# A change to a kernel

A Trainium2 kernel in raw Bass. Each change is traced through the code before it is run; then its result is given, and at the end why.

## The inputs

The reference program's inputs, by name, type and shape:

~~~text
x: float32 [512, 512]
src: int32 [16896]
dst: int32 [16896]
edge_type_2: int32 [16896]
L0_gnn_Wq: float32 [512, 512]
L0_gnn_bq: float32 [512]
L0_gnn_Wk: float32 [512, 512]
L0_gnn_bk: float32 [512]
L0_gnn_Wv: float32 [512, 512]
L0_gnn_bv: float32 [512]
L0_gnn_Wo: float32 [512, 512]
L0_gnn_bo: float32 [512]
L0_gnn_W1: float32 [512, 1024]
L0_gnn_b1: float32 [1024]
L0_gnn_W2: float32 [1024, 512]
L0_gnn_b2: float32 [512]
L0_gnn_g1: float32 [512]
L0_gnn_be1: float32 [512]
L0_gnn_g2: float32 [512]
L0_gnn_be2: float32 [512]
L1_gnn_lin_W: float32 [512, 512]
L1_gnn_lin_b: float32 [512]
L1_gnn_lin_a: float32 [512]
L1_gnn_conv_W1: float32 [2, 512, 512]
L1_gnn_conv_b1: float32 [2, 512]
L1_gnn_conv_a: float32 [2]
L1_gnn_conv_W2: float32 [2, 512, 512]
L1_gnn_conv_b2: float32 [2, 512]
L1_gnn_bn_gamma: float32 [2, 512]
L1_gnn_bn_beta: float32 [2, 512]
L2_gnn_W: float32 [512, 512]
L2_gnn_b: float32 [512]
L3_gnn_basis1: float32 [30, 512, 512]
L3_gnn_att1: float32 [2, 30]
L3_gnn_gate_w1: float32 [2, 512, 1]
L3_gnn_root1: float32 [512, 512]
L3_gnn_bias1: float32 [512]
L3_gnn_basis2: float32 [30, 512, 512]
L3_gnn_att2: float32 [2, 30]
L3_gnn_gate_w2: float32 [2, 512, 1]
L3_gnn_root2: float32 [512, 512]
L3_gnn_bias2: float32 [512]
~~~

## The kernel

This version passes the check below. Parts that the changes do not touch are left out, as marked.

~~~python
from contextlib import ExitStack
import concourse.bass as bass
import numpy as np
from concourse import mybir
F32 = mybir.dt.float32
F32R = mybir.dt.float32r
BF16 = mybir.dt.bfloat16
F16 = mybir.dt.float16
I32 = mybir.dt.int32
ALU = mybir.AluOpType
ACT = mybir.ActivationFunctionType
P = 128
N = 512
D = 512
C = D // P
HEADS = 8
HD = D // HEADS
# ... lines 18 to 34 left out
RELS = 2
KB = C * BASES
Q = RELS * C
COLT = 4
UNITS = P // COLT
# ... lines 40 to 44 left out
STEP_UNITS = 3
LATE = 1
ATTENTION_BATCHES = (EARLY_UNITS + GAP_UNITS + 2 * C * STEP_UNITS) // BATCH
WEIGHTS = ("q", "k", "v", "o", "f1a", "f1b", "f2a", "f2b", "lin",
           "c1_0", "c2_0", "c1_1", "c2_1", "gcn", "root1", "root2")
PLACE = {"q": 0, "k": 1, "v": 2, "o": 3, "f1a": "hT", "f1b": "landing", "f2a": "hT", "f2b": 0, "lin": 1,
         "c1_0": "landing", "c2_0": "hT", "c1_1": "landing", "c2_1": "hT", "gcn": "landing", "root1": 2,
# ... lines 52 to 58 stand in the diff
             "c2_0": ("ff2_psum", C), "c1_1": ("weight_parts", 4 * C),
             "c2_1": ("weight_parts", 5 * C), "gcn": ("weight_parts", 6 * C),
             "root1": ("c2_1_psum", C), "root2": ("c2_1_psum", C)}
T_ORDER = ("h1T", "hT2", "agg0", "agg1", "agg2")
ROWS = ("bv", "bo", "g1", "be1", "b2", "g2", "be2", "lin_b", "lin_a", "gcn_b", "bias1", "bias2")
RSLOTS = 5
COLS = {}
for _name, _n in (("bq", C), ("bk", C), ("b1", 2 * C), ("c1b", 2 * C), ("c2b", 2 * C), ("gam", 2 * C),
                  ("bet", 2 * C), ("gw1", RELS * C), ("gw2", RELS * C)):
    COLS[_name] = sum(n for _, n in COLS.values()), _n
NCOLS = sum(n for _, n in COLS.values())
def build(nc, x, src, dst, etype, weights, rows, cols, alphas, att, basis, scratch, out):
    with ExitStack() as ctx:
# ... lines 72 to 74 left out
        def sem(name):
            if name not in names:
                names[name] = ctx.enter_context(nc.semaphore(name))
            return names[name]
        bank = [ctx.enter_context(nc.psum_tensor(f"bank{i}", [P, N], F32)) for i in range(4)]
        sbank = ctx.enter_context(nc.psum_tensor("sbank", [P, HEADS, N // 2], F32))
        bank += [sbank[:, 2 * i:2 * i + 2, :].rearrange("p a n -> p (a n)") for i in range(4)]
        def places(*uses):
            made = []
            for use in uses[:-1]:
                with ExitStack() as early:
                    made += [early.enter_context(nc.sbuf_tensor(*t)) for t in use]
            return made + [ctx.enter_context(nc.sbuf_tensor(*t)) for t in uses[-1]]
        xr = sb("xr", [P, C, D])
        hr = sb("hr", [P, C, D])
        hT = sb("hT", [P, C, D])
        qkw, hT_hi, hT_lo = places(
            [("qkw", [P, 2 * C, D], F32)], [("hT_hi", [P, C, D], F32R), ("hT_lo", [P, C, D], F32R)])
        no_edge, row_sum, sum_tmp, adj, adjT_r = places(
            [("no_edge", [P, C, N], BF16), ("row_sum", [P, 2, N // 2], F32), ("sum_tmp", [P, 2, N // 2], F32)],
# ... lines 95 to 125 stand in the diff
        colsb = sb("colsb", [P, NCOLS])
        alph = sb("alph", [P, 2])
        ident = sb("ident", [P, P])
        never = sb("never", [P, P], BF16)
        bq8 = sb("bq8", [P, C])
        stat = sb("stat", [P, 8, C, 12])
        gcn_s = sb("gcn_s", [P, C, 8])
        gate = sb("gate", [P, 2, C, RELS])
# ... lines 134 to 139 left out
        hot_s = cnt[:, :, :, :].rearrange("p r c n -> p (r c n)").bitcast(BF16).rearrange("p (r n) -> p r n", r=HOT)
        hot_d = adjT[:, 0:2, :].rearrange("p a n -> p (a n)").bitcast(BF16).rearrange("p (r n) -> p r n", r=HOT)
        packed = adjT[:, 3, :].bitcast(I32)
        digits = s01[:, :, :].bitcast(I32)
# ... lines 144 to 146 left out
        def row(name):
            return rring[:, ROWS.index(name) % RSLOTS, :]
        def weight(name):
            slot = PLACE[name]
            if slot in ("hT", "landing"):
                return (hT if slot == "hT" else landing)[:, :, :]
            return (wring01, wring23)[slot // 2][:, slot % 2, :, :]
# ... lines 154 to 159 stand in the diff
            eng.wait_ge(sem(f"row_slot{i % RSLOTS}_loaded"), 16 * (i // RSLOTS + 1))
        def need_weight(eng, name):
            place = [w for w in WEIGHTS if PLACE[w] == PLACE[name]]
            eng.wait_ge(sem(f"weight_{PLACE[name]}_loaded"), 16 * (place.index(name) + 1))
        def unit_bank(b):
            return bank[6 if b == 0 else 2 + b % 2 if b < ATTENTION_BATCHES + LATE else 6 + (b + LATE) % 2]
        def place_of(h):
            return 4 * (h // 4) + 2 * (h % 2) + h % 4 // 2
        def probs_of(it):
            return s01[:, (it % 2) * C:(it % 2 + 1) * C, :].rearrange("p c (a n) -> p (c a) n", a=2)
        def st(use, c, a, b=None):
            return stat[:, use, c, a:(a + 1 if b is None else b)]
        def norms(use, c):
            return 2 * C + 2 * c + use - 1 if use in (2, 3) else use * C + c + 1
        def blk(t, c):
            return slice(c * t, (c + 1) * t)
        with nc.Block() as block:
            @block.sync
            def _(sp):
                for i, e in enumerate((src, dst, etype)):
                    sp.dma_start(edge_i[:, i, :], e).then_inc(sem("edges_loaded"), 16)
# ... lines 181 to 185 left out
                for layer in range(2):
                    for c in range(C):
                        for r in range(RELS):
                            q = r * C + c
                            sp.dma_start(attw[c * BASES:(c + 1) * BASES, layer, 0, q:q + 1],
                                         att[layer, r, :].rearrange("(b a) -> b a", a=1)).then_inc(
                                             sem("att_loaded"), 16)
                for n in range(2 * UNITS + BATCH):
# ... lines 194 to 200 left out
                    if n % BATCH == BATCH - 1 and n >= 2 * BATCH - 1:
# ... lines 202 to 204 left out
                        for j in range(COLT):
                            at = j * UNITS + g * BATCH
                            sp.dma_start(scratch[layer, at:at + BATCH, :, :].rearrange("g q o -> (g q) o"),
                                         stage[32 * j:32 * j + 32, b % SLOTS, :]).then_inc(
                                             sem(f"w_stored{b % SLOTS}"), 16)
                for c in range(C):
                    sp.wait_ge(sem("rel1_out_sum"), c + 1)
                    sp.dma_start(out[:, c, :], hr[:, c, :]).then_inc(sem("out_stored"), 16)
                sp.wait_ge(sem("out_stored"), 16 * C)
            @block.gpsimd
            def _(pool):
                pool.memset(attw[:, :, :, :], 0.0).then_inc(sem("att_zero"), 1)
# ... lines 217 to 224 left out
                for i in range(4):
                    pool.dma_start(weight(WEIGHTS[i]), weights[i]).then_inc(sem(f"weight_{i}_loaded"), 16)
                pool.wait_ge(sem("att_loaded"), 16 * 2 * Q)
                for g in range(1, BATCH):
                    pool.tensor_copy(attw[0:KB, :, g, blk(Q, g)], attw[0:KB, :, 0, 0:Q]).then_inc(
# ... lines 230 to 233 left out
                def load_weight(name):
# ... lines 235 to 237 left out
                    pool.dma_start(weight(name), weights[i]).then_inc(sem(f"weight_{PLACE[name]}_loaded"), 16)
# ... lines 239 to 243 left out
                def load_w(layer):
                    for slot in range(SLOTS):
                        pool.wait_ge(sem(f"w_stored{slot}"), stored(slot, (layer + 1) * BATCHES))
                    if layer:
                        pool.wait_ge(sem("w_lo"), RELS)
# ... lines 249 to 269 left out
            def _(act):
                def root(use, c):
# ... lines 272 to 278 left out
                def turn(done, dest, c, base=4):
                    act.wait_ge(sem(done + "_psum"), c + 1)
                    act.copy(dest[:, :, blk(P, c)],
                             bank[base + c % 2][:, :].rearrange("p (f n) -> p f n", f=C)).then_inc(
                                 sem("T_hi" if done in T_ORDER else done), 1)
                def split_weight(name):
                    need_weight(act, name)
                    act.wait_ge(sem(PARTS[name][1]), PARTS[name][2])
                    if name == "c1_0":
                        act.wait_ge(sem("weight_parts"), 3 * C)
                    for k in range(C):
                        act.copy(weight_parts(name)[0][:, k, :], weight(name)[:, k, :]).then_inc(
                            sem("weight_hi"), 1)
                def take(done, dest, c, bias=0.0, func=ACT.Identity, b=None):
                    act.wait_ge(sem(done + "_psum"), c + 1)
# ... lines 294 to 296 left out
                def stage_units(n):
                    for u in (next(unit) for _ in range(n)):
# ... lines 299 to 304 left out
                        act.copy(stage[:, b % SLOTS, :], unit_bank(b)[:, :]).then_inc(
# ... lines 306 to 333 left out
                for n in range(ECH):
                    if on_act(n):
# ... lines 336 to 341 left out
                        act.activation(hot_d[:, n % HOT, :], distance[:, i % 2, :], ACT.Relu,
                                       scale=minus_w[:, n:n + 1], bias=weight_f[:, n:n + 1]).then_inc(
# ... lines 344 to 358 left out
                def invert(it):
# ... lines 360 to 362 left out
                    act.activation(row_sum[:, 1, :], row_sum[:, 1, :], ACT.Exp, scale=-1.0).then_inc(
                        sem("row_inverse"), 1)
                def take_scores(it):
                    act.wait_ge(sem("scores_psum"), 4 * it + 2)
                    act.copy(softmax_tmp[:, :, :], sbank[:, 0:4, :]).then_inc(sem("scores"), 1)
# ... lines 368 to 410 left out
                def batch_norm(l, c):
                    act.wait_ge(sem(f"bnb{l}"), c + 1)
                    act.activation(s1[:, c, :], s1[:, c, :], ACT.Relu, scale=st(4 + l, c, 10),
                                   bias=st(4 + l, c, 11)).then_inc(sem(f"bn{l}"), 1)
                def x3_hi(c):
                    act.wait_ge(sem("x3_psum"), c + 1)
                    act.copy(x_hi[:, :, blk(P, c)],
                             bank[4 + c % 2][:, :].rearrange("p (f n) -> p f n", f=C)).then_inc(sem("x3_hi"), 1)
                for c in range(C):
# ... lines 420 to 422 left out
                    act.copy(hT_hi[:, c, :], bank[C + c][:, :]).then_inc(sem("T_hi"), 1)
                split_weight("c2_0")
                for l in range(2):
# ... lines 426 to 429 left out
                    split_weight("gcn" if l else "c1_1")
                    take(f"c2_{l}", s1[:, 0, :], 0, col("c2b", l * C))
                    take(f"c2_{l}", s1[:, 1, :], 1, col("c2b", l * C + 1))
                    root(4 + l, 0)
                    root(4 + l, 1)
                    take(f"c2_{l}", s1[:, 2, :], 2, col("c2b", l * C + 2))
                    batch_norm(l, 0)
                    root(4 + l, 2)
                    batch_norm(l, 1)
                    take(f"c2_{l}", s1[:, 3, :], 3, col("c2b", l * C + 3))
                    if l == 0:
                        batch_norm(0, 2)
                        root(4, 3)
# ... lines 443 to 452 left out
                        split_weight("c2_1")
                        stage_units(2)
                    else:
                        batch_norm(1, 2)
                        root(5, 3)
# ... lines 458 to 462 left out
                root(6, 0)
                for c in range(C):
                    if c + 1 < C:
                        root(6, c + 1)
                    act.wait_ge(sem("gcn_nb"), c + 1)
                    act.activation(hr[:, c, :], xr[:, c, :], ACT.Relu, scale=gcn_s[:, c, 3:4],
                                   bias=gcn_s[:, c, 4:5]).then_inc(sem("h_gcn"), 1)
                    act.wait_ge(sem("h_gcn"), c + 1)
                    act.copy(x_hi[:, c, :], hr[:, c, :]).then_inc(sem("h_gcn_hi"), 1)
                    if c == 0:
# ... lines 473 to 500 stand in the diff
                                   bias=st(7, c, 10)).then_inc(sem("h_rel0"), 1)
# ... lines 502 to 538 stand in the diff
                def step(ins):
                    steps[0] += 1
                    ins.then_inc(sem("dve_step"), 1)
                    return steps[0]
                def after(n):
                    dve.wait_ge(sem("dve_step"), n)
                dve.wait_ge(sem("edges_loaded"), 48)
                dve.tensor_copy(src_f, edge_i[:, 0, :]).then_inc(sem("edge_step"), 1)
                dve.tensor_scalar(dst_part[:, 0, :], edge_i[:, 1, :], P - 1, None, ALU.bitwise_and).then_inc(
                    sem("edge_step"), 1)
                dve.tensor_scalar(dst_part[:, 1, :], edge_i[:, 1, :], P.bit_length() - 1, None,
                                  ALU.logical_shift_right).then_inc(sem("edge_step"), 1)
                dve.tensor_scalar(rel1, edge_i[:, 2, :], 0.0, None, ALU.not_equal).then_inc(sem("edge_step"), 1)
                dve.wait_ge(sem("edge_step"), 4)
                dve.tensor_copy(dst_lo, dst_part[:, 0, :]).then_inc(sem("edge_step"), 1)
                dve.scalar_tensor_tensor(field, rel1, float(C), dst_part[:, 1, :], ALU.mult, ALU.add).then_inc(
                    sem("edge_step"), 1)
                dve.wait_ge(sem("edge_step"), 6)
                dve.tensor_scalar(edge_w[:, :], field, -FBITS * 2.0 ** 23, 127 * 2.0 ** 23, ALU.mult,
# ... lines 558 to 579 left out
                def take_v(c):
# ... lines 581 to 583 left out
                    dve.tensor_tensor(vr[:, c, :], bank[c][:, :], row("bv"), ALU.add).then_inc(sem("v"), 1)
# ... lines 585 to 593 left out
                def plus_bo(c):
# ... lines 595 to 597 left out
                    dve.tensor_tensor(hr[:, c, :], hr[:, c, :], row("bo"), ALU.add).then_inc(sem("h_plus_bo"), 1)
# ... lines 599 to 629 left out
                NH = N // 2
# ... lines 631 to 645 left out
                with dve.If(fits < 1):
# ... lines 647 to 649 left out
                    dve.tensor_copy(dst_f, edge_i[:, 1, :]).then_inc(sem("slow_step"), 1)
                    for r in range(RELS):
# ... lines 652 to 661 left out
                        for c in range(C):
                            dve.tensor_copy(cnt[:, r, c, :], bank[c][:, :]).then_inc(sem("slow_copied"), 1)
                    dve.wait_ge(sem("slow_copied"), RELS * C)
                    for c in range(C):
                        find_no_edge(cnt[:, 0, c, :], cnt[:, 1, c, :], c, "slow_step")
                    dve.wait_ge(sem("slow_counted"), RELS + 4)
                    dve.tensor_copy(tmp[:, :, :], sbank[:, 0:4, :]).then_inc(sem("slow_step"), 1)
                    dve.wait_ge(sem("slow_step"), 1 + RELS + C + 1)
                    dve.tensor_tensor(tmp[:, :, :], tmp[:, :, :], sbank[:, 4:8, :], ALU.max).then_inc(
                        sem("slow_step"), 1)
                    dve.wait_ge(sem("slow_step"), 1 + RELS + C + 2)
                    dve.tensor_tensor(tmp[:, 0:2, :], tmp[:, 0:2, :], tmp[:, 2:4, :], ALU.max).then_inc(
                        sem("slow_step"), 1)
                    dve.wait_ge(sem("slow_step"), 1 + RELS + C + 3)
                    dve.tensor_tensor(tmp[:, 0, :], tmp[:, 0, :], tmp[:, 1, :], ALU.max).then_inc(
                        sem("slow_step"), 1)
                    dve.wait_ge(sem("slow_step"), 1 + RELS + C + 4)
                def split_weight(name, ks=range(C)):
                    hi, lo = weight_parts(name)
                    i = IN_PARTS.index(name)
                    for k in ks:
                        dve.wait_ge(sem("weight_hi"), i * C + k + 1)
                        dve.tensor_tensor(lo[:, k, :], weight(name)[:, k, :], hi[:, k, :].bitcast(F32),
                                          ALU.subtract).then_inc(sem("weight_parts"), 1)
                def T_lo(done, c, base=4):
                    dve.wait_ge(sem("T_hi"), T_ORDER.index(done) * C + c + 1)
                    if done in ("h1T", "hT2"):
                        dve.tensor_tensor(hT_lo[:, :, blk(P, c)],
                                          bank[base + c % 2][:, :].rearrange("p (f n) -> p f n", f=C),
                                          hT_hi[:, :, blk(P, c)].bitcast(F32), ALU.subtract).then_inc(sem(done), 1)
                    else:
                        at = C + c if done == "agg0" else c
                        dve.tensor_tensor(hT_lo[:, c, :], bank[at][:, :], hT_hi[:, c, :].bitcast(F32),
                                          ALU.subtract).then_inc(sem(done), 1)
                def centre(it):
# ... lines 697 to 699 left out
                    for half in range(2):
                        heads = slice(4 * half, 4 * half + 4)
                        dve.tensor_tensor(sc[:, heads, :], sbank[:, heads, :],
                                          tmp[:, 0:1, :].to_broadcast([P, 4, NH]), ALU.subtract).then_inc(
# ... lines 704 to 751 left out
                for c in range(C):
                    dve.wait_ge(sem("h1T_psum"), c + 1)
                    dve.tensor_tensor(vr[:, c, :], vr[:, c, :], row("b2"), ALU.add).then_inc(sem("h1_plus_b2"), 1)
# ... lines 755 to 758 left out
                dve.wait_ge(sem("adjT"), C)
                for c in range(C):
                    dve.tensor_copy(adjT_r[:, c, :], adjT[:, c, :]).then_inc(sem("adjT_r"), 1)
                def split(x, c, done):
                    after(step(dve.tensor_copy(x_hi[:, c, :], x[:, c, :])))
                    dve.tensor_tensor(x_lo[:, c, :], x[:, c, :], x_hi[:, c, :].bitcast(F32),
                                      ALU.subtract).then_inc(sem(done), 1)
# ... lines 766 to 794 left out
                split_weight("c2_0")
# ... lines 796 to 803 left out
                def x3_lo(c):
                    dve.wait_ge(sem("x3_hi"), c + 1)
                    dve.tensor_tensor(x_lo[:, :, blk(P, c)], bank[4 + c % 2][:, :].rearrange("p (f n) -> p f n", f=C),
                                      x_hi[:, :, blk(P, c)].bitcast(F32), ALU.subtract).then_inc(sem("x3"), 1)
                for l in range(2):
                    for c in range(C):
                        dve.wait_ge(sem(f"c1_{l}_sum"), c + 1)
                        after(step(dve.tensor_scalar(vr[:, c, :], s0[:, c, :], 0.0, alph[:, l:l + 1], ALU.min,
                                                     ALU.mult)))
                        after(step(dve.scalar_tensor_tensor(vr[:, c, :], s0[:, c, :], 0.0, vr[:, c, :], ALU.max,
                                                            ALU.add)))
                        split(vr, c, f"c1_{l}")
# ... lines 816 to 823 left out
                    if l == 0:
                        x3_lo(1)
                        split_weight("c1_1", (0, 1))
                        x3_lo(2)
                        T_lo("agg1", 0)
                        split_weight("c1_1", (2,))
                        x3_lo(3)
                        split_weight("c1_1", (3,))
                        for c in range(1, C):
                            T_lo("agg1", c)
                        split_weight("c2_1")
                for c in range(C + 2):
                    if c < C:
                        dve.wait_ge(sem("x4_psum"), c + 1)
                        dve.tensor_tensor(xr[:, c, :], xr[:, c, :], bank[c][:, :], ALU.add).then_inc(
                            sem("x5"), 1)
                        dve.wait_ge(sem("x5"), c + 1)
                        norm_stats(6, xr[:, c, :], c)
                    if 1 <= c <= C:
                        dve.wait_ge(sem("dinv"), 1)
                        dve.wait_ge(sem("rstd"), norms(6, c - 1))
                        scale, bias = gcn_s[:, c - 1, 3:4], gcn_s[:, c - 1, 4:5]
                        after(step(dve.tensor_scalar(scale, st(6, c - 1, 9), gcn_s[:, c - 1, 2:3], None, ALU.mult)))
                        dve.tensor_scalar(bias, st(6, c - 1, 6), scale, -1.0, ALU.mult, ALU.mult).then_inc(
                            sem("gcn_nb"), 1)
                    if c >= 2:
                        dve.wait_ge(sem("h_gcn_hi"), c - 1)
                        dve.tensor_tensor(x_lo[:, c - 2, :], hr[:, c - 2, :], x_hi[:, c - 2, :].bitcast(F32),
                                          ALU.subtract).then_inc(sem("h_gcn_parts"), 1)
                need_row(dve, "gcn_b")
# ... lines 854 to 859 stand in the diff
                                                        ALU.mult, ALU.add)))
                    after(step(dve.scalar_tensor_tensor(s1[:, c, :], s0[:, c, :], 0.01, s0[:, c, :], ALU.mult,
                                                        ALU.max)))
                    dve.wait_ge(sem("h_gcn"), c + 1)
                    dve.tensor_tensor(xr[:, c, :], xr[:, c, :], s1[:, c, :], ALU.add).then_inc(sem("x6"), 1)
                    dve.wait_ge(sem("x6"), c + 1)
# ... lines 866 to 919 stand in the diff
                    dve.tensor_tensor(hr[:, c, :], bank[c][:, :], xr[:, c, :], ALU.add).then_inc(
                        sem("rel1_out_sum"), 1)
            @block.tensor
            def _(pe):
                def turn(src, c, ready, done, free=None, base=4):
                    pe.wait_ge(sem(ready), c + 1)
                    if c >= 2:
                        pe.wait_ge(sem(done), c - 1)
                    elif free:
                        pe.wait_ge(sem(free), C)
                    for f in range(C):
                        mm = pe.transpose(bank[base + c % 2][:, blk(P, f)], src[:, c, blk(P, f)], ident[:, :])
                    mm.then_inc(sem(done + "_psum"), 1)
                unit = iter(range(2 * UNITS))
                def units(n):
                    for u in (next(unit) for _ in range(n)):
# ... lines 936 to 941 left out
                        for j in range(COLT):
                            mm = pe.matmul(unit_bank(b)[32 * j:32 * j + 32, :], attw[0:KB, u // UNITS, g, :],
                                           bring[0:KB, u % BATCH, j, :], start=(g == 0), stop=(g == BATCH - 1),
                                           tile_position=(0, 32 * j), skip_group_check=True)
                        mm.then_inc(sem("basis_used"), 1)
# ... lines 947 to 949 left out
                def parts_tile(a, b, c, k, t_major):
                    for i, j in ((0, 0), (0, 1), (1, 0)):
                        lhs, rhs = (b[j], a[i]) if t_major else (a[i], b[j])
                        mm = pe.matmul(bank[c][:, :], lhs[:, k, blk(P, c)], rhs[:, k, :],
                                       start=(k == 0 and i == j), stop=(k == C - 1 and i == 1))
                    return mm
                def need_parts(wname):
                    pe.wait_ge(sem("weight_parts"), (IN_PARTS.index(wname) + 1) * C)
                def parts_stage(wname, x, ready, done, order=None, t_major=True):
                    need_parts(wname)
                    seen = 0
                    for c, k in order or IN_PAIRS:
                        need = max(k, c) + 1
                        if ready and need > seen:
                            pe.wait_ge(sem(ready), need)
                            seen = need
                        mm = parts_tile(x, weight_parts(wname), c, k, t_major)
                        if k == C - 1:
                            mm.then_inc(sem(done), 1)
                hT_parts, x_parts = (hT_hi, hT_lo), (x_hi, x_lo)
                def aggregate(ready, done, order=IN_PAIRS, cs=range(C), first_bank=0):
                    def both(dt, counts):
                        seen = 0
                        for c, k in order:
                            if c not in cs:
                                continue
                            need = (k if order is ALL_BANKS else max(k, c)) + 1
                            if ready and need > seen:
                                seen = need
                                pe.wait_ge(sem(ready), seen)
                            for i, x in enumerate((x_hi, x_lo)):
                                mm = pe.matmul(bank[first_bank + c][:, :], x[:, k, blk(P, c)].bitcast(dt), counts[:, k, :],
                                               start=(k == 0 and i == 0), stop=(k == C - 1 and i == 1))
                            if k == C - 1:
                                mm.then_inc(sem(done), 1)
# ... lines 985 to 994 left out
                def qkv_tile(t):
# ... lines 996 to 1001 left out
                    for k in range(C):
                        a, b = ((w[:, k, blk(P, c)], hT[:, k, :]) if which < 2 else
                                (hT[:, k, blk(P, c)], w[:, k, :]))
                        mm = pe.matmul(bank[c][:, :], a, b, start=(k == 0), stop=(k == C - 1))
                    mm.then_inc(sem("qkv"[which] + "_psum"), 1)
# ... lines 1007 to 1018 left out
                NH = N // 2
# ... lines 1020 to 1040 left out
                def attend(it):
# ... lines 1042 to 1046 left out
                    for h in range(HEADS):
                        at = HD * (h % 2)
                        mm = pe.matmul(bank[h // 4][at:at + HD, blk(NH, h // 2 % 2)], vr[:, m, blk(HD, h)],
# ... lines 1050 to 1052 left out
                    mm.then_inc(sem("pv_used"), 1)
# ... lines 1054 to 1067 left out
                with pe.If(fits < 1):
# ... lines 1069 to 1071 left out
                    for r in range(RELS):
                        if r:
                            pe.wait_ge(sem("slow_copied"), C)
                        for c in range(C):
                            mm = pe.matmul(bank[c][:, :], zeros[:, 0:P], zeros[:, :], start=True, stop=False)
                        mm.then_inc(sem("slow_used"), 1)
                        with pe.Fori(0, ECH) as n:
                            pe.wait_ge(sem("slow_hot"), n * 2 + (2 * ECH * r + 2))
                            for c in range(C):
                                mm = pe.matmul(bank[c][:, :], slow_d[:, blk(P, c)], slow_s, start=False, stop=False)
                            mm.then_inc(sem("slow_used"), 1)
                        for c in range(C):
                            mm = pe.matmul(bank[c][:, :], zeros[:, 0:P], zeros[:, :], start=False, stop=True)
                        mm.then_inc(sem("slow_counted"), 1)
                    pe.wait_ge(sem("slow_step"), 1 + RELS + C)
# ... lines 1087 to 1090 left out
                def project(c):
# ... lines 1092 to 1096 left out
                    for k in range(C):
                        mm = pe.matmul(bank[C + c][:, :], qT[:, k, blk(P, c)], weight("o")[:, k, :], start=(k == 0),
                                       stop=(k == C - 1))
                    mm.then_inc(sem("o_psum"), 1)
# ... lines 1101 to 1129 left out
                for c in range(C):
                    if c == C - 1:
                        turn(hr, 0, "h2", "hT2", "adjT")
                        turn(hr, 1, "h2", "hT2", "adjT")
                    for k in range(2 * C):
                        pe.wait_ge(sem("ff1"), max(k + 1, C + c + 1))
                        mm = pe.matmul(bank[c][:, :], s01[:, k, blk(P, c)], (w_a if k < C else w_b)[:, k % C, :],
                                       start=(k == 0), stop=(k == 2 * C - 1))
                    mm.then_inc(sem("ff2_psum"), 1)
                need_parts("lin")
                def lin_tile(c):
                    pe.wait_ge(sem("hT2"), c + 1)
                    pe.wait_ge(sem("x1"), c + 1)
                    for k in range(C):
                        mm = parts_tile(hT_parts, weight_parts("lin"), c, k, False)
                    mm.then_inc(sem("lin_psum"), 1)
                lin_tile(0)
                turn(hr, 2, "h2", "hT2")
                lin_tile(1)
                turn(hr, 3, "h2", "hT2")
# ... lines 1150 to 1157 left out
                parts_stage("c2_0", x_parts, "c1_0", "c2_0_psum")
                def aggregate_column(c):
                    pe.wait_ge(sem("x3"), c + 1)
                    aggregate(None, "agg1_psum", order=BY_TILE, cs=(c,))
                turn(s1, 0, "bn0", "x3", "hT2")
                turn(s1, 1, "bn0", "x3", "hT2")
                units(2)
                aggregate_column(0)
                turn(s1, 2, "bn0", "x3")
                aggregate_column(1)
                turn(s1, 3, "bn0", "x3")
# ... lines 1169 to 1171 left out
                parts_stage("c1_1", hT_parts, "agg1", "c1_1_psum")
                parts_stage("c2_1", x_parts, "c1_1", "c2_1_psum")
                units(2)
                pe.wait_ge(sem("c2_1"), C)
                for f in range(C):
                    pe.wait_ge(sem("bn1"), f + 1)
                    for c in range(C):
                        mm = pe.transpose(bank[c][:, blk(P, f)], s1[:, f, blk(P, c)], ident[:, :])
                        if f == C - 1:
                            mm.then_inc(sem("x4_psum"), 1)
                units(4)
                pe.wait_ge(sem("x5"), C)
                aggregate("h_gcn_parts", "agg2_psum", order=ALL_BANKS)
                units(2)
                parts_stage("gcn", hT_parts, "agg2", "gcn_psum", t_major=False)
                def gates(layer, c):
                    pe.wait_ge(sem(f"relT{layer}"), c + 1)
                    for k in range(C):
# ... lines 1190 to 1261 stand in the diff
    import concourse.bacc as bacc
    from concourse.bass_utils import run_bass_kernel_spmd
    i = {k: np.asarray(v) for k, v in inputs.items()}
    edge = {k: np.ascontiguousarray(i[k].reshape(ECH, P).T) for k in ("src", "dst", "edge_type_2")}
    w1, w2 = i["L0_gnn_W1"], i["L0_gnn_W2"]
    conv1, conv2 = i["L1_gnn_conv_W1"], i["L1_gnn_conv_W2"]
    weights = np.stack([_chunked(w) for w in (
        i["L0_gnn_Wq"], i["L0_gnn_Wk"], i["L0_gnn_Wv"], i["L0_gnn_Wo"], w1[:, :D], w1[:, D:], w2[:D], w2[D:],
# ... lines 1270 to 1274 left out
    cols = np.concatenate([i[k].reshape(-1, P).T for k in (
        "L0_gnn_bq", "L0_gnn_bk", "L0_gnn_b1", "L1_gnn_conv_b1", "L1_gnn_conv_b2", "L1_gnn_bn_gamma",
        "L1_gnn_bn_beta")] + [
            i[k][:, :, 0].reshape(RELS, C, P).transpose(2, 1, 0).reshape(P, -1)
            for k in ("L3_gnn_gate_w1", "L3_gnn_gate_w2")], axis=1)
    basis = np.concatenate([
        i[k].reshape(BASES, C, COLT, UNITS, D).transpose(3, 1, 0, 2, 4).reshape(UNITS, KB, COLT, D)
# ... lines 1282 to 1290 left out
    scratch = nc.dram_tensor("w_scratch", (2, P, Q, D), F32, kind="Internal").ap()
    out = nc.dram_tensor("out_0", (P, C, D), F32, kind="ExternalOutput").ap()
    build(nc, *args, scratch, out)
    r = run_bass_kernel_spmd(nc, [{f"in_{k}": a for k, a in arrays.items()}], core_ids=[0])
    return np.ascontiguousarray(r.results[0]["out_0"].transpose(1, 0, 2)).reshape(N, D)
~~~

## The check

Each version is built for the chip and then run in the instruction-level simulator with its race detector on. The run must end, and the outputs must be finite and agree with the reference within bounds. A version can fail by a data race, a semaphore race, a deadlock, NaN or inf, wrong values, a read of memory that it has not written, or a refusal by the build. The simulator fills memory that was never written with NaN and refuses most reads of bytes that still belong to an earlier tile.

## Change 1, to the kernel above

~~~diff
--- before.py
+++ after.py
@@ -52,7 +52,7 @@
          "root2": 3}
 PARTS = {"f1a": (0, "k_psum", C), "f1b": (1, "o_psum", C), "lin": (1, "ff1_psum", 2 * C),
          "c1_0": (0, "ff2_psum", C), "c2_0": (1, "lin_psum", C), "c1_1": (0, "c1_0_psum", C),
-         "c2_1": (1, "c2_0_psum", C), "gcn": (0, "c1_1_psum", C)}
+         "c2_1": (1, "c2_0_psum", C), "gcn": (0, "c1_1_psum", C), "root1": (None, "agg2_psum", C), "root2": (None, "root_psum", C)}
 IN_PARTS = tuple(PARTS)
 LAST_READ = {"f1a": ("v_psum", C), "f1b": ("v_psum", C), "f2a": ("weight_parts", C),
              "c1_0": ("weight_parts", 2 * C), "f2b": ("ff1_psum", C), "lin": ("ff1_psum", C),
@@ -95,31 +95,32 @@
             [("adj", [P, C, N], F32)], [("adjT_r", [P, C, N], F32R)])
         qT, kT = qkw[:, 0:C, :], qkw[:, C:2 * C, :]
         cnt = sb("cnt", [P, 2, C, N])
-        vr, adjT, G0_hi, G0_lo = places(
+        vr, adjT, xT_hi, xT_lo = places(
             [("vr", [P, C, D], F32), ("adjT", [P, C, N], F32)],
-            [("G0_hi", [P, C, D], F32R), ("G0_lo", [P, C, D], F32R)])
-        s01, gated0_hi, gated0_lo = places(
+            [("xT_hi", [P, C, D], F32R), ("xT_lo", [P, C, D], F32R)])
+        s01, y0_hi, y0_lo = places(
             [("s01", [P, 2 * C, D], F32)],
-            [("gated0_hi", [P, C, D], F32R), ("gated0_lo", [P, C, D], F32R)])
+            [("y0_hi", [P, C, D], F32R), ("y0_lo", [P, C, D], F32R)])
         s0, s1 = s01[:, 0:C, :], s01[:, C:2 * C, :]
         bring, w_hi, w_lo = places(
             [("bring", [P, BATCH, COLT, D], F32)],
             [("w_hi", [P, 2 * C, D], F32R), ("w_lo", [P, 2 * C, D], F32R)])
-        stage, attw, _, landing, G1_hi, G1_lo = places(
+        stage, attw, _, landing, y1_hi, y1_lo = places(
             [("stage", [P, SLOTS, D], F32), ("attw", [P, 2, BATCH, 32], F32),
              ("unused2", [P, D - 2 * BATCH * 32], F32), ("landing", [P, C, D], F32)],
-            [("G1_hi", [P, C, D], F32R), ("G1_lo", [P, C, D], F32R)])
+            [("y1_hi", [P, C, D], F32R), ("y1_lo", [P, C, D], F32R)])
         wring01, w0_hi, w0_lo = places(
             [("wring01", [P, 2, C, D], F32)], [("w0_hi", [P, C, D], F32R), ("w0_lo", [P, C, D], F32R)])
         wring23, w1_hi, w1_lo = places(
             [("wring23", [P, 2, C, D], F32)], [("w1_hi", [P, C, D], F32R), ("w1_lo", [P, C, D], F32R)])
         cnt_r = (w0_hi, w0_lo)
-        softmax_tmp, edge_i, dst_part, edge_f, edge_w, _, gated1_hi, gated1_lo = places(
+        softmax_tmp, edge_i, dst_part, edge_f, edge_w, _, root_hi, root_lo = places(
             [("softmax_tmp", [P, C, N // 2], F32), ("edge_i", [P, 3, ECH], I32),
              ("dst_part", [P, 2, ECH], I32), ("edge_f", [P, 5, ECH], F32), ("edge_w", [P, ECH], I32),
              ("unused", [P, 2 * C * D - C * N // 2 - 11 * ECH], F32)],
-            [("gated1_hi", [P, C, D], F32R), ("gated1_lo", [P, C, D], F32R)])
-        x_hi, x_lo = gated1_hi, gated1_lo
+            [("root_hi", [P, C, D], F32R), ("root_lo", [P, C, D], F32R)])
+        x_hi, x_lo = root_hi, root_lo
+        Y_parts = ((y0_hi, y0_lo), (y1_hi, y1_lo))
         src_f, dst_lo, rel1, field, minus_w = (edge_f[:, a, :] for a in range(5))
         weight_f = edge_w[:, :].bitcast(F32)
         rring = sb("rring", [P, RSLOTS, D])
@@ -154,6 +155,8 @@
         def stored(slot, groups):
             return sum(b % SLOTS == slot for b in range(groups)) * COLT * 16
         def weight_parts(name):
+            if PARTS[name][0] is None:
+                return root_hi, root_lo
             return ((w0_hi, w0_lo), (w1_hi, w1_lo))[PARTS[name][0]]
         def need_row(eng, name):
             i = ROWS.index(name)
@@ -473,28 +476,31 @@
                         stage_units(4)
                 for c in range(C):
                     take("agg2", hT_hi[:, c, :], c)
+                split_weight("root1")
                 stage_units(2)
                 def gates(layer, c):
                     act.wait_ge(sem("gates_psum"), layer * C + c + 1)
                     act.activation(gate[:, layer, c, :], bank[4 + c % 2][:, 0:RELS], ACT.Sigmoid).then_inc(
                         sem("sigmoid"), 1)
-                def gated(layer, c):
-                    act.wait_ge(sem("sigmoid"), layer * C + c + 1)
-                    for rel, g in enumerate((gated0_hi, gated1_hi)):
-                        act.activation(g[:, c, :], hr[:, c, :], ACT.Copy,
-                                       scale=gate[:, layer, c, rel:rel + 1]).then_inc(sem("gated_hi"), 1)
-                def G_hi(layer, rel):
+                def rel_turn(layer, c):
+                    act.wait_ge(sem(f"relT{layer}_psum"), c + 1)
+                    turned = bank[4 + c % 2][:, :].rearrange("p (f n) -> p f n", f=C)
+                    act.copy(xT_hi[:, :, blk(P, c)], turned).then_inc(sem("xT_hi"), 1)
+                    act.copy(hT[:, :, blk(P, c)], turned).then_inc(sem(f"relT{layer}"), 1)
+                def Y_hi(layer, rel):
                     for c in range(C):
-                        act.wait_ge(sem(f"G{rel}_psum"), layer * C + c + 1)
-                        act.copy((G0_hi, G1_hi)[rel][:, c, :], bank[rel * C + c][:, :]).then_inc(sem("G_hi"), 1)
+                        act.wait_ge(sem("sigmoid"), layer * C + c + 1)
+                        act.wait_ge(sem("Y_psum"), (layer * RELS + rel) * C + c + 1)
+                        act.activation(Y_parts[rel][0][:, c, :], bank[C + c][:, :], ACT.Copy,
+                                       scale=gate[:, layer, c, rel:rel + 1]).then_inc(sem("Y_hi"), 1)
                 def split_w(layer, rel):
                     if layer:
-                        act.wait_ge(sem("rel_psum"), C)
+                        act.wait_ge(sem("Y_psum"), (rel + 1) * C)
                     else:
                         act.wait_ge(sem("basis_used"), 2 * UNITS)
                     act.wait_ge(sem("w_loaded"), 16 * (layer + 1))
                     act.copy(w_hi[:, blk(C, rel), :], qkw[:, blk(C, rel), :]).then_inc(sem("w_hi"), 1)
-                act.wait_ge(sem("weight_parts"), len(IN_PARTS) * C)
+                act.wait_ge(sem("weight_parts"), (IN_PARTS.index("gcn") + 1) * C)
                 def relu7(c):
                     act.wait_ge(sem("nbias7"), c + 1)
                     act.activation(hr[:, c, :], xr[:, c, :], ACT.Relu, scale=st(7, c, 9),
@@ -502,37 +508,35 @@
                 root(7, 0)
                 root(7, 1)
                 relu7(0)
-                turn("relT0", hT, 0)
+                rel_turn(0, 0)
                 root(7, 2)
                 relu7(1)
                 stage_units(2)
-                turn("relT0", hT, 1)
+                rel_turn(0, 1)
                 root(7, 3)
                 relu7(2)
                 relu7(3)
                 gates(0, 0)
                 gates(0, 1)
                 stage_units(2)
-                turn("relT0", hT, 2)
-                turn("relT0", hT, 3)
+                rel_turn(0, 2)
+                rel_turn(0, 3)
+                split_w(0, 0)
                 gates(0, 2)
                 gates(0, 3)
-                for c in range(C):
-                    gated(0, c)
-                split_w(0, 0)
-                G_hi(0, 0)
                 split_w(0, 1)
                 for slot in range(SLOTS):
                     act.wait_ge(sem(f"w_stored{slot}"), stored(slot, 2 * BATCHES))
-                G_hi(0, 1)
-                for c in range(C):
-                    turn("relT1", hT, c)
+                Y_hi(0, 0)
+                Y_hi(0, 1)
+                split_weight("root2")
+                split_w(1, 0)
+                split_w(1, 1)
+                for c in range(C):
+                    rel_turn(1, c)
                     gates(1, c)
-                    gated(1, c)
-                split_w(1, 0)
-                G_hi(1, 0)
-                split_w(1, 1)
-                G_hi(1, 1)
+                Y_hi(1, 0)
+                Y_hi(1, 1)
             @block.vector
             def _(dve):
                 steps = [0]
@@ -854,6 +858,12 @@
                 split_weight("gcn")
                 for c in range(C):
                     T_lo("agg2", c)
+                split_weight("root1")
+                def xT_lo_part(layer, c):
+                    dve.wait_ge(sem("xT_hi"), layer * C + c + 1)
+                    dve.tensor_tensor(xT_lo[:, :, blk(P, c)],
+                                      bank[4 + c % 2][:, :].rearrange("p (f n) -> p f n", f=C),
+                                      xT_hi[:, :, blk(P, c)].bitcast(F32), ALU.subtract).then_inc(sem("xT"), 1)
                 for c in range(C):
                     dve.wait_ge(sem("gcn_psum"), c + 1)
                     after(step(dve.scalar_tensor_tensor(s0[:, c, :], bank[c][:, :], gcn_s[:, c, 2:3], row("gcn_b"),
@@ -866,54 +876,48 @@
                     norm_stats(7, xr[:, c, :], c)
                     if c:
                         nbias(7, c - 1)
+                    if c >= 2:
+                        xT_lo_part(0, c - 2)
                 nbias(7, C - 1)
+                xT_lo_part(0, 2)
+                xT_lo_part(0, 3)
                 need_row(dve, "bias1")
                 need_row(dve, "bias2")
-                def gated_lo(layer, c):
-                    for rel, (hi, lo) in enumerate(((gated0_hi, gated0_lo), (gated1_hi, gated1_lo))):
-                        dve.wait_ge(sem("gated_hi"), (layer * C + c) * RELS + rel + 1)
-                        dve.scalar_tensor_tensor(lo[:, c, :], hr[:, c, :], gate[:, layer, c, rel:rel + 1],
+                def Y_lo(layer, rel):
+                    hi, lo = Y_parts[rel]
+                    for c in range(C):
+                        dve.wait_ge(sem("Y_hi"), (layer * RELS + rel) * C + c + 1)
+                        dve.scalar_tensor_tensor(lo[:, c, :], bank[C + c][:, :], gate[:, layer, c, rel:rel + 1],
                                                  hi[:, c, :].bitcast(F32), ALU.mult, ALU.subtract).then_inc(
-                                                     sem(f"gated{rel}"), 1)
-                def G_lo(layer, rel):
-                    hi, lo = ((G0_hi, G0_lo), (G1_hi, G1_lo))[rel]
-                    for c in range(C):
-                        dve.wait_ge(sem("G_hi"), (layer * RELS + rel) * C + c + 1)
-                        dve.tensor_tensor(lo[:, c, :], bank[rel * C + c][:, :], hi[:, c, :].bitcast(F32),
-                                          ALU.subtract).then_inc(sem(f"G{rel}"), 1)
+                                                     sem(f"Y{rel}"), 1)
                 def split_w(layer, rel):
                     dve.wait_ge(sem("w_hi"), layer * RELS + rel + 1)
                     dve.tensor_tensor(w_lo[:, blk(C, rel), :], qkw[:, blk(C, rel), :],
                                       w_hi[:, blk(C, rel), :].bitcast(F32), ALU.subtract).then_inc(
                                           sem("w_lo"), 1)
+                split_w(0, 0)
+                split_w(0, 1)
                 dve.wait_ge(sem("gcn_psum"), C)
-                for rel in range(RELS):
-                    dve.tensor_copy(cnt_r[rel][:, :, :], cnt[:, rel, :, :]).then_inc(sem("cnt_r"), 1)
-                for c in range(C):
-                    gated_lo(0, c)
-                split_w(0, 0)
-                G_lo(0, 0)
-                split_w(0, 1)
+                dve.tensor_copy(cnt_r[0][:, :, :], cnt[:, 0, :, :]).then_inc(sem("cnt_r"), 1)
+                Y_lo(0, 0)
+                dve.tensor_copy(cnt_r[1][:, :, :], cnt[:, 1, :, :]).then_inc(sem("cnt_r"), 1)
+                Y_lo(0, 1)
+                split_weight("root2")
                 for c in range(C):
                     dve.wait_ge(sem("h_rel0"), c + 1)
                     dve.tensor_tensor(xr[:, c, :], xr[:, c, :], row("bias2"), ALU.add).then_inc(
                         sem("x_plus_bias2"), 1)
-                G_lo(0, 1)
-                dve.wait_ge(sem("gated0"), C)
-                dve.wait_ge(sem("gated1"), C)
+                split_w(1, 0)
+                split_w(1, 1)
                 for c in range(C):
                     dve.wait_ge(sem("rel_psum"), c + 1)
                     after(step(dve.tensor_tensor(hr[:, c, :], bank[c][:, :], row("bias1"), ALU.add)))
                     dve.tensor_scalar(hr[:, c, :], hr[:, c, :], 0.0, None, ALU.max).then_inc(sem("rel0_out"), 1)
                     if c:
-                        gated_lo(1, c - 1)
-                gated_lo(1, C - 1)
-                split_w(1, 0)
-                G_lo(1, 0)
-                split_w(1, 1)
-                G_lo(1, 1)
-                dve.wait_ge(sem("gated0"), 2 * C)
-                dve.wait_ge(sem("gated1"), 2 * C)
+                        xT_lo_part(1, c - 1)
+                xT_lo_part(1, C - 1)
+                Y_lo(1, 0)
+                Y_lo(1, 1)
                 dve.wait_ge(sem("x_plus_bias2"), C)
                 for c in range(C):
                     dve.wait_ge(sem("rel_psum"), C + c + 1)
@@ -1190,72 +1194,83 @@
                         mm = pe.matmul(bank[4 + c % 2][:, 0:RELS], hT[:, k, blk(P, c)],
                                        col(f"gw{layer + 1}", k * RELS, RELS), start=(k == 0), stop=(k == C - 1))
                     mm.then_inc(sem("gates_psum"), 1)
-                def G(layer, rel, ks):
-                    parts = ((gated0_hi, gated0_lo), (gated1_hi, gated1_lo))[rel]
-                    def rounds(dt, counts):
-                        for k in ks:
-                            pe.wait_ge(sem(f"gated{rel}"), layer * C + k + 1)
-                            for f in range(C):
-                                if k == 0 and layer and not rel:
-                                    pe.wait_ge(sem("rel0_out"), f + 1)
-                                for i, g in enumerate(parts):
-                                    mm = pe.matmul(bank[rel * C + f][:, :], g[:, k, blk(P, f)].bitcast(dt),
-                                                   counts[:, k, :], start=(k == 0 and i == 0),
-                                                   stop=(k == C - 1 and i == 1))
-                                if k == C - 1:
-                                    mm.then_inc(sem(f"G{rel}_psum"), 1)
+                def rel_root(layer, c):
+                    need_parts(f"root{layer + 1}")
+                    pe.wait_ge(sem("xT"), layer * C + c + 1)
+                    for k in range(C):
+                        for i, j in ((0, 0), (0, 1), (1, 0)):
+                            mm = pe.matmul(bank[c][:, :], (xT_hi, xT_lo)[i][:, k, blk(P, c)],
+                                           (root_hi, root_lo)[j][:, k, :], start=(k == 0 and i == j), stop=False)
+                    mm.then_inc(sem("root_psum"), 1)
+                def Y_tiles(layer, rel):
+                    pe.wait_ge(sem("w_lo"), RELS * layer + rel + 1)
+                    if not rel:
+                        pe.wait_ge(sem("sigmoid"), (layer + 1) * C)
+                    for c in range(C):
+                        if rel:
+                            pe.wait_ge(sem("Y0"), layer * C + c + 1)
+                        for k in range(C):
+                            for i, j in ((0, 0), (0, 1), (1, 0)):
+                                mm = pe.matmul(bank[C + c][:, :], (xT_hi, xT_lo)[i][:, k, blk(P, c)],
+                                               (w_hi, w_lo)[j][:, rel * C + k, :], start=(k == 0 and i == j),
+                                               stop=(k == C - 1 and i == 1))
+                        mm.then_inc(sem("Y_psum"), 1)
+                def gather(layer, rel, cs):
+                    def both(dt, counts):
+                        for c in cs:
+                            for k in range(C):
+                                for i, y in enumerate(Y_parts[rel]):
+                                    mm = pe.matmul(bank[c][:, :], counts[:, k, blk(P, c)], y[:, k, :].bitcast(dt),
+                                                   start=False, stop=(rel == RELS - 1 and k == C - 1 and i == 1))
+                            if rel == RELS - 1:
+                                mm.then_inc(sem("rel_psum"), 1)
+                    pe.wait_ge(sem(f"Y{rel}"), (layer + 1) * C)
                     with pe.If(fits < 1):
-                        rounds(F32, cnt[:, rel, :, :])
+                        both(F32, cnt[:, rel, :, :])
                     with pe.Else():
-                        pe.wait_ge(sem("cnt_r"), RELS)
-                        rounds(F32R, cnt_r[rel])
-                def rel_tile(layer, c):
-                    w = weight(f"root{layer + 1}")
-                    pe.wait_ge(sem("G0"), layer * C + c + 1)
-                    for k in range(C):
-                        pe.matmul(bank[c][:, :], hT[:, k, blk(P, c)], w[:, k, :], start=(k == 0), stop=False)
-                    if c == 0:
-                        pe.wait_ge(sem("w_lo"), RELS * (layer + 1))
-                        pe.wait_ge(sem("G1"), (layer + 1) * C)
-                    for rel, (g_hi, g_lo) in enumerate(((G0_hi, G0_lo), (G1_hi, G1_lo))):
-                        for k in range(C):
-                            for a, b in ((g_hi, w_hi), (g_hi, w_lo), (g_lo, w_hi)):
-                                mm = pe.matmul(bank[c][:, :], a[:, k, blk(P, c)], b[:, rel * C + k, :],
-                                               start=False, stop=(rel == 1 and k == C - 1 and a is g_lo))
-                    mm.then_inc(sem("rel_psum"), 1)
-                def turn_rel(layer, ready, c, free):
+                        pe.wait_ge(sem("cnt_r"), rel + 1)
+                        both(F32R, cnt_r[rel])
+                def turn_rel(layer, ready, c):
                     if c >= 2:
                         pe.wait_ge(sem("sigmoid"), layer * C + c - 1)
-                    turn(hr, c, ready, f"relT{layer}", free)
-                turn_rel(0, "h_rel0", 0, "x5")
+                        pe.wait_ge(sem("xT"), layer * C + c - 1)
+                    turn(hr, c, ready, f"relT{layer}")
+                turn_rel(0, "h_rel0", 0)
                 units(2)
-                turn_rel(0, "h_rel0", 1, "x5")
+                turn_rel(0, "h_rel0", 1)
                 gates(0, 0)
+                rel_root(0, 0)
                 gates(0, 1)
                 units(2)
-                turn_rel(0, "h_rel0", 2, None)
-                turn_rel(0, "h_rel0", 3, None)
+                turn_rel(0, "h_rel0", 2)
+                rel_root(0, 1)
+                turn_rel(0, "h_rel0", 3)
+                rel_root(0, 2)
                 gates(0, 2)
                 gates(0, 3)
+                rel_root(0, 3)
                 pe.wait_ge(sem("stage_ready"), 2 * BATCHES)
-                G(0, 0, range(C))
-                G(0, 1, range(C))
-                need_weight(pe, "root1")
-                rel_tile(0, 0)
-                rel_tile(0, 1)
-                for c in range(C - 1):
-                    turn_rel(1, "rel0_out", c, "G1")
-                    gates(1, c)
-                    if c + 2 < C:
-                        rel_tile(0, c + 2)
-                G(1, 0, (0,))
-                turn_rel(1, "rel0_out", C - 1, None)
-                gates(1, C - 1)
-                G(1, 0, range(1, C))
-                G(1, 1, range(C))
-                need_weight(pe, "root2")
-                for c in range(C):
-                    rel_tile(1, c)
+                Y_tiles(0, 0)
+                Y_tiles(0, 1)
+                gather(0, 0, range(C))
+                gather(0, 1, range(C - 1))
+                turn_rel(1, "rel0_out", 0)
+                gather(0, 1, (C - 1,))
+                turn_rel(1, "rel0_out", 1)
+                rel_root(1, 0)
+                gates(1, 0)
+                gates(1, 1)
+                turn_rel(1, "rel0_out", 2)
+                rel_root(1, 1)
+                turn_rel(1, "rel0_out", 3)
+                rel_root(1, 2)
+                gates(1, 2)
+                gates(1, 3)
+                rel_root(1, 3)
+                Y_tiles(1, 0)
+                Y_tiles(1, 1)
+                gather(1, 0, range(C))
+                gather(1, 1, range(C))
 def _chunked(w):
     return np.ascontiguousarray(w.reshape(C, P, -1).transpose(1, 0, 2))
 def kernel(**inputs):
~~~

### Trace

1. The diff, hunk by hunk.
- `PARTS` gains `root1` and `root2`, indices 8 and 9 of `IN_PARTS`.
- Aliases change. xT_hi/xT_lo lie over vr/adjT, y0 over s01, y1 over stage/attw/landing, root_hi/lo are x_hi/x_lo.
- `weight_parts` returns the root pair.
- ACT: `split_weight("root1")`, `rel_turn`, `Y_hi`, new `split_w` gates, a narrowed `weight_parts` wait, new order.
- DVE: root splits, `xT_lo_part` (banks 4, 5), `Y_lo` (banks 4 to 7), `cnt_r` and `split_w` reordered.
- PE: `rel_root` (banks 0 to 3), `Y_tiles` (banks 4 to 7), `gather` (banks 0 to 3), and `turn_rel` without `free`.

2. Root splits. ACT calls them in the order gcn, root1, root2, so `weight_hi` reaches 36 and 40 as DVE expects with i=8 and 9. Does root1 overwrite x_hi while agg2 reads it? ACT waits `agg2_psum` at 4, which follows every x_hi/x_lo matmul. Root2 waits `root_psum` at 4, the last layer-0 root read. `need_parts("root1")` wants 36, and DVE produces it before the gcn loop. The narrowed ACT wait is 8*4=32, reached without root2, so no cycle arises there.

3. Aliased buffers. ACT's first xT_hi write follows `relT0_psum`, hence `h_rel0`, hence DVE work issued after the printed vr reads. y0 is written after `sigmoid` and `Y_psum`, beyond x6, so the s0/s1 reads are done. y1_hi covers stage and attw: `w_stored` for all slots precedes `Y_hi(0, 0)`, and `basis_used` at 2*UNITS was waited in `split_w(0, 0)`. y1_lo covers landing, whose last weight, gcn, was split by DVE itself and waited by ACT at 32. These hold.

4. w_hi/w_lo. For layer 1, ACT waits `Y_psum` at 4, then 8, before it rewrites halves 0 and 1. DVE follows through `w_hi` 3 and 4. `Y_tiles(1, 0)` waits `w_lo` 3. Moving `split_w(0, 0)` before `gates(0, 2)` needs the basis units finished; PE has `units(2)` before `turn_rel(..., 2)`, and ACT stages them first. The rest of `load_w` is left out, so its other waits stay unjudged.

5. Y path. `Y_tiles(0, 0)` fills banks 4 to 7 after `sigmoid` 4 and the `stage_ready` wait. `Y_tiles(0, 1)` for c waits `Y0` c+1, whose DVE increment follows `Y_hi`, so both readers of bank 4+c are done. `gather` waits `Y0` or `Y1` at 4 and adds to banks 0 to 3 with start=False, after `rel_root` started them. `turn_rel(1, 0)` writes bank 4 after PE waited `Y1` 4, so the removed "G1" free is covered. The removed "x5" free is covered by the earlier `pe.wait_ge(sem("x5"), C)` before agg2. The suspicion about removed frees closes.

6. Banks 4 and 5 in the turn phase. `rel_turn(0, 0)` on ACT does `act.copy(xT_hi..., turned).then_inc(sem("xT_hi"))`, then `act.copy(hT..., turned).then_inc(sem("relT0"))`. The DVE reader `xT_lo_part(0, 0)` waits only `xT_hi` 1 and reads the whole of bank 4. Are the second ACT read and the DVE read ordered? Nothing orders them: DVE does not wait `relT0`, and ACT does not wait `xT`. The Trainium skill's PSUM page counts two engines in one bank and quadrant as a collision even when both only read.

7. Who next writes bank 4? `turn_rel` for c=2 waits `relT0` 1, `sigmoid` 1 and `xT` 1, so that overwrite is guarded. But `gates(0, 0)` comes earlier. Its text is `pe.wait_ge(sem(f"relT{layer}"), c + 1)` followed at once by the k loop writing `bank[4 + c % 2][:, 0:RELS]`; the line numbers leave no room for another wait. PE order is `turn_rel(0,0)`, `units(2)`, `turn_rel(0,1)`, `gates(0, 0)`, `rel_root(0, 0)`. The `xT` 1 wait sits in `rel_root(0, 0)`, after the gate matmuls.

8. Does another chain put `xT_lo_part(0, 0)` before `gates(0, 0)`? `turn_rel(0, 1)` waits `h_rel0` 2, which needs `nbias7` 2, produced by DVE's `nbias(7, 1)` at c=2. In that trip `xT_lo_part(0, c - 2)` stands after `nbias(7, c - 1)`. So the increment that reaches PE is issued before the DVE read. `relT0` 1 comes from ACT, which has not waited for that read by then. No edge covers it: DVE reads bank 4 columns 0 to 511 while PE may write columns 0 and 1 of it.

9. Next trips. `gates(0, 1)` writes bank 5 with `xT` known only to 1 from `rel_root(0, 0)`, while `xT_lo_part(0, 1)` needs `xT` 2. DVE reaches that part only at c=3, after `norm_stats(7, ...)` and `nbias(7, 2)`, so it can be late. `gates(0, 2)` follows `rel_root(0, 2)`, which waits `xT` 3, and is covered. `gates(0, 3)` has only `xT` 3 and needs 4. In layer 1, `gates(1, 0)` follows `rel_root(1, 0)` with `xT` 5 and is covered, but `gates(1, 1)` and `gates(1, 3)` are again one short.

10. Layer 1 reuse of xT and the low banks. ACT rewrites xT_hi after `relT1_psum`, which PE issues behind both layer-0 `Y_tiles`; matmuls complete in order per the Trainium skill's TensorE page. `rel_root(1, c)` restarts bank c after `rel0_out` c+1, waited by `turn_rel(1, c)`. The DVE order `Y_lo(0,1)`, root2 split, `split_w(1, ...)`, then `rel_psum` matches what ACT and PE supply. No cycle shows in the printed lines.

11. Weighing. The aliases, weight counts and Y handshakes close. The open places found in these steps are the gate matmuls into banks 4 and 5 against the DVE low-part reads, and the ACT hT copy against the DVE read of the same bank. Both lack an ordering edge on every schedule, and the first is a true write against read. A race detector would be expected to stop here, before any value comparison.

Verdict before the run: it fails with a data race (chance of passing: 6 in 100).

### Result

The version failed with a data race.

~~~text
PsumBankConflict: PSUM bank conflict (core 0): DVE READ(sbank) and the earlier Activation READ(sbank) both use PSUM bank 4, partitions 0-31, and nothing orders them: the earlier instruction is Activation instruction #376 and engine DVE is only synchronized with Activation instructions through #375.
Prior Instruction I-1181 : ACT TensorCopy out=[dt.float32@hT_set:[[2048, 128], [512, 4], [1, 128]]] in=[dt.float32@sbank_set:[[2048, 128], [1, 512]]]  update:S[relT0]++1
Current Instruction I-2659 : DVE TensorTensor wait:S[xT_hi]>=1 out=[dt.float32r@xT_lo_set:[[2048, 128], [512, 4], [1, 128]]] in=[dt.float32@sbank_set:[[2048, 128], [1, 512]], dt.float32@xT_hi_set:[[2048, 128], [512, 4], [1, 128]]] op=AluOpType.subtract  update:S[xT]++1
~~~

## Trying a fix

Step 6 found the named conflict: the Activation read of bank 4 that increments `relT0` is #376, while DVE's `xT_hi` wait reaches only #375. `xT_lo_part` must also wait for `relT`. Steps 7 to 9 found the gate matmuls' missing `xT` wait, mended in `gates` for both layers.

~~~diff
--- before.py
+++ after.py
@@ -862,4 +862,5 @@
                 def xT_lo_part(layer, c):
                     dve.wait_ge(sem("xT_hi"), layer * C + c + 1)
+                    dve.wait_ge(sem(f"relT{layer}"), c + 1)
                     dve.tensor_tensor(xT_lo[:, :, blk(P, c)],
                                       bank[4 + c % 2][:, :].rearrange("p (f n) -> p f n", f=C),
@@ -1191,4 +1192,5 @@
                 def gates(layer, c):
                     pe.wait_ge(sem(f"relT{layer}"), c + 1)
+                    pe.wait_ge(sem("xT"), layer * C + c + 1)
                     for k in range(C):
                         mm = pe.matmul(bank[4 + c % 2][:, 0:RELS], hT[:, k, blk(P, c)],
~~~

Both Activation reads of the turned bank now precede the DVE read, and that read precedes the gate matmul that overwrites columns 0 and 1. The new waits could close a cycle, but each needs only transposes that PE issued earlier and gate results already behind it: `gates(1, 1)` needs `xT` 6, whose `rel_turn(1, 1)` needs only `gates(1, 0)`. The remaining risk is a hidden fault in the left-out loading waits or in the accumulation across branches. Chance of passing: 81 in 100.

The patched version passed the check.

The run confirms that the two waits close both faults without a deadlock; the patched version was not run on a chip, and no run tested either wait alone. It gives up the overlap of the ACT `hT` copy with the DVE read. The forecast's "each needs only" is false: `xT` 1 also stands behind `nbias(7, 1)`, and `xT` 6 behind `rel_psum` 3. In `turn_rel` the `xT` wait is redundant, and was so before the patch, because an earlier `rel_root` had waited for at least the same count.

## Why change 1 failed

The rule that decides the case is on the Trainium skill's PSUM page: two engines in one bank and quadrant conflict even when both only read. Every pair of such reads therefore needs an order, in either direction; here DVE's wait had to cover both ACT reads, because the second ACT read does not wait for DVE.

The old `turn("relT0", hT, c)` made one ACT read of the bank, and no DVE read stood beside it. The older `T_lo` reads a bank too, but only after the single ACT copy that `T_hi` signals.

The gate matmuls follow the plainer rule that a write waits for every reader. Before the change ACT's `relT` increment was enough, because ACT was the only reader.

A chip would be exposed too: by the skill page, overlapping reads raise `PSUM_COLLISION` and mostly return wrong data. Whether they overlap depends on timing.

The trace in hindsight. Step 6 decided the reported fault. Steps 7 to 9 add a second one, the gate matmuls in banks 4 and 5. Recounted, `gates(0, 0)` has no `xT` wait before it and needs 1, `gates(0, 1)` has 1 and needs 2, `gates(0, 3)` has 3 and needs 4, `gates(1, 1)` has 5 and needs 6, `gates(1, 3)` has 7 and needs 8. No run reported this fault, since the first one stopped earlier and the patched version mends both. For `gates(0, 2)`, `gates(1, 0)` and `gates(1, 2)` the new wait repeats what `rel_root` already waited. The pass agrees with the alias and handshake closings of steps 2 to 5 and 10. Step 4 left unprinted `load_w` waits open, and the pass shows no fault there.

To carry over. When a second consumer of a PSUM bank is added on another engine, check that each of its reads is ordered, one way or the other, against every access of the first engine to the same bank and quadrant, not just against the copy that makes its operand, and that every later write there by another engine is ordered after the new reader, by its own wait or by one before it.
